# A change to a kernel

A Trainium2 kernel in raw Bass. Each change is traced through the code before it is run; then its result is given, and at the end why.

## The inputs

From the reference program:

~~~python
kernel_name = 'mk_adaln_d1_jaxref_r8_2cc42c'
~~~

The reference program's inputs, by name, type and shape:

~~~text
L0_attn_x: float32 [4, 512, 128]
L0_attn_Wq: float32 [128, 128]
L0_attn_bq: float32 [128]
L0_attn_Wk: float32 [128, 128]
L0_attn_bk: float32 [128]
L0_attn_Wv: float32 [128, 128]
L0_attn_bv: float32 [128]
L0_attn_Wo: float32 [128, 128]
L0_attn_bo: float32 [128]
L0_ffn_Wm: float32 [128, 128]
L0_ffn_bm: float32 [128]
L0_ffn_expert_emb: float32 [16, 16]
L0_ffn_W1: float32 [16, 16, 64]
L0_ffn_b1: float32 [16, 64]
L0_ffn_W2: float32 [16, 64, 16]
L0_ffn_b2: float32 [16, 16]
L0_ffn_Wo: float32 [128, 128]
L0_ffn_bo: float32 [128]
L0_c: float32 [4, 128]
L0_wmod: float32 [128, 768]
~~~

## The kernel

This version passes the check below. Parts that the changes do not touch are left out, as marked.

~~~python
from contextlib import ExitStack
import numpy as np
import concourse.bass as bass
from concourse import mybir
ALU = mybir.AluOpType
ACT = mybir.ActivationFunctionType
AX = mybir.AxisListType
BF16 = mybir.dt.bfloat16
F32 = mybir.dt.float32
P = 128
NB, T, D = 4, 512, 128
TT = T // P
NH, HS = 16, 8
NR = HS // 2
NP = NH // 2
BLK = 64
NS = T // BLK
NG = 2
GP = NP // NG
VW = P // GP
FH, FD, NE, FI = 8, 16, 16, 64
# ... lines 22 to 28 left out
PARTS_L = (0, 0, 0, 1, 1, 2)
PARTS_R = (0, 1, 2, 0, 1, 0)
NC = len(PARTS_L)
SHIFT = 6
TROWS = NC * FD + 3
# ... lines 34 to 43 left out
LN_LINKS, ROPE_LINKS, SHIFT_LINKS, NORM_LINKS, SPLIT_LINKS, ROUTE_LINKS = 7, 4, 4, 2, 3, (0, 5, 10, 14)
MAX_UNITS = [(s, k, n) for s in reversed(range(NS))
             for n in [min(GP, T // (BLK * (s + 1)))] for k in range(0, GP, n)]
# ... lines 47 to 53 stand in the diff
EH = NEP // 2
UNITS = NG * NU + len(STEPS) * EH
RING = 8
CONSUMED = NG * NS + 2 * len(STEPS)
GMS = 2 * FH
HALVES = 2 * len(STEPS)
MAXIMA = [[("max", g, u) for u in range(len(MAX_UNITS))] for g in range(NG)]
# ... lines 61 to 67 left out
TAIL_AT = {"yT": 3, "ao": 5, "x1T": 9, "tT": 10, "lg": 11, "cb0": CB0_LATE}
TAIL_ROUTE_AT = 30
PREPARE = ["xT", "ue", "uo"]
UNITS0 = [[("max", g, u) for u in range(len(MAX_UNITS))] for g in range(NG)]
# ... lines 72 to 74 left out
def slots():
    order = [("early", k) for k in range(2)]
    late = []
    for g in range(NG):
        for blk in range(NS):
            order += [("scores", g, u) for u in range(NU) if SCORE_UNITS[u][0] == blk and (g or u >= EARLY)]
            if len(late) == 2:
                order += late
                late = []
            late.append(("weigh", g, blk))
    return order
def columns_of(slot):
    if slot[0] == "early":
        return sum(columns_of(("scores", 0, u)) for u in range(EARLY // 2 * slot[1], EARLY // 2 * (slot[1] + 1)))
    if slot[0] == "scores":
# ... lines 90 to 102 left out
def opening():
    def ahead(uses):
        return [("second", use) for use in uses]
    parts = [PREPARE + ["v"] + ahead(PREPARE), ALONE]
    parts += [[use if phase == "first" else (phase, use) for uses in WOVEN.values() for phase, use in uses]]
    parts[2] += ahead(["v", ("oT", 0), ("oT", 1)])
    parts += [ahead(LEFT[:-2]), ahead(LEFT[-2:])]
# ... lines 110 to 116 left out
                last[k] = n
            uses.append(use)
    previous = [max((m for m in range(n) if banks[m] == banks[n]), default=None) for n in range(len(uses))]
# ... lines 120 to 126 stand in the diff
MISC = {("first", 0): OPENING, ("loop", 0): MIDDLE, ("loop", 1): MIDDLE,
        ("late", NB - 2): ["yT", "ao", "x1T", "tT", "lg", ("oT", 0), "wT", ("oT", 1)]
        + [use if use == "cb0" else ("tail", use) for _, use in sorted((at, use) for use, at in TAIL_AT.items())]
        + ["cb1", ("tail", "wT"), "fo"],
        ("last", NB - 1): ["cb0", "cb1", "cb1+", "fo", "fo+"]}
MISC_START, n = {}, 0
for phase, uses in MISC.items():
    MISC_START[phase] = n
    n += len(uses)
HOSTS = {"tail": ("late", NB - 2), "second": ("first", 0)}
SOFT, EXPERT = NG * NU, len(STEPS) * EH
CONSUMER = {"softmax": [u // NU * NS + SCORE_UNITS[u % NU][0] for u in range(SOFT)],
            "experts": [2 * (u // EH) + 1 for u in range(EXPERT)]}
GROUPS = {"softmax": NG * NS, "experts": 2 * len(STEPS)}
assert SOFT % RING == 0 and EXPERT % RING == 0
def softmax_at(m, turn=None):
    if turn is None and m == 0:
        return 0, 0, None
    b = m - 1 if turn is None else turn
    return UNITS * b + SOFT, CONSUMED * b + GROUPS["softmax"], "experts"
def experts_at(b, last=False):
    if last:
        return UNITS * b + SOFT, CONSUMED * b + GROUPS["softmax"], "experts"
    return UNITS * b + 2 * SOFT, CONSUMED * b + 2 * GROUPS["softmax"], "softmax"
# ... lines 151 to 153 left out
Q_BLOCKS = [[(c, a) for c in range(NC) for a in range(2) if (PARTS_L[c] == 0) == first] for first in (True, False)]
K_BLOCKS = [(c, a, j) for c, j in enumerate(PARTS_R) for a in range(2)]
STACKED = {"k_dense": 16 * NC, "q_block0": 16 * len(Q_BLOCKS[0]), "q_block1": 16 * len(Q_BLOCKS[1]), "q_dense": 16 * NC, "k_block": 32 * NC}
FROM_SCALAR = 3
ENDS = [("", slice(0, T // 2), slice(0, TT // 2)), ("+", slice(T // 2, T), slice(TT // 2, TT))]
CREDIT = {
    "misc_read": 2, "ring_read": 2, "nm_ready": NG,
    "k_dense_stacked": STACKED["k_dense"], "q_block0_stacked": 0, "q_block1_stacked": STACKED["q_block1"], "q_dense_stacked": STACKED["q_dense"],
    "k_block_stacked": 0, "shift_stacked0": 96,
    "shift_stacked1": 96, "t_stacked": 16 * NC, "gm_ready0": GMS // 2, "gm_ready1": GMS // 2, "biased": GMS // 2, "stored": 16,
}
def build(nc, x, pack_a, pack_b, pack_c, w1_rows, shift_ones, out):
    with ExitStack() as ctx:
        def sb(name, shape, dt=F32):
            return ctx.enter_context(nc.sbuf_tensor(name, shape, dt))
        big = ctx.enter_context(nc.psum_tensor("big", [P, 4, T], F32))
        misc = ctx.enter_context(nc.psum_tensor("misc", [P, 2, T], F32))
        acc = ctx.enter_context(nc.psum_tensor("acc", [P, 2, T], F32))
# ... lines 172 to 179 left out
        xs = sb("xs", [P, NB, TT, D])
# ... lines 181 to 183 left out
        minus_half = sb("minus_half", [P, TT])
# ... lines 185 to 190 left out
        modb = sb("modb", [P, 2, 6])
# ... lines 192 to 198 left out
        var = sb("var", [P, 2, TT])
        rpow = sb("rpow", [P, 2, TT])
# ... lines 201 to 203 left out
        hT = sb("hT", [P, T])
# ... lines 205 to 212 left out
        vals = sb("vals", [P, NP, NS, VW])
# ... lines 214 to 220 left out
        yT = sb("yT", [P, T])
# ... lines 222 to 228 left out
        lg = sb("lg", [P, TT * FH, NE])
# ... lines 230 to 235 left out
        wT = sb("wT", [P, T])
        gm = sb("gm", [P, GMS, T])
        combT = sb("combT", [P, 2, T])
        sums = [osb, yT]
# ... lines 240 to 280 left out
        def wait_bank_free(eng, here, name):
            if here[0] in ("first", "second"):
                before = OPENING_PREVIOUS[use_of(here, name)]
                if before is not None:
                    eng.wait_ge(s["misc_read"], before + 1 + CREDIT["misc_read"])
# ... lines 286 to 289 left out
        def wait_read(eng, here, name):
            eng.wait_ge(s["misc_read"], use_of(here, name) + 1 + CREDIT["misc_read"])
        def wait_stacked(eng, stack, b):
# ... lines 293 to 295 left out
            eng.wait_ge(s[name], b * STACKED[stack] + CREDIT[name])
        def wait_consumed(eng, phase, c):
            eng.wait_ge(s["consumed"], phase[1] + c + 1)
# ... lines 299 to 303 left out
        def wait_softmax_over(eng, m, turn=None):
            if turn is not None:
                wait_consumed(eng, softmax_at(None, turn), GROUPS["softmax"] - 1)
            elif m:
                wait_consumed(eng, softmax_at(m - 1), GROUPS["softmax"] - 1)
# ... lines 309 to 317 left out
        def shift_rows(eng, b, g, halves=range(2)):
            eng.wait_ge(s["nm_ready"], b * NG + g + 1 + CREDIT["nm_ready"])
# ... lines 320 to 337 left out
        def _(sp):
            xv = x.rearrange("b (t p) d -> p b t d", p=P)
            sp.dma_start(xs[:, 0], xv[:, 0]).then_inc(s["x0_loaded"], 16)
            sp.dma_start(cc[:, :], pack_c).then_inc(s["c_loaded"], 16)
            sp.dma_start(ca[:, :], pack_a).then_inc(s["a_loaded"], 16)
            sp.dma_start(xs[:, 1], xv[:, 1]).then_inc(s["x1_loaded"], 16)
            sp.dma_start(w1f, w1_rows).then_inc(s["w1_loaded"], 16)
            sp.dma_start(cb[:, :], pack_b).then_inc(s["b_loaded"], 16)
            for b in range(2, NB):
                sp.dma_start(xs[:, b], xv[:, b]).then_inc(s["x_loaded"], 16)
            for n in ("k_dense_stacked", "q_block1_stacked", "q_dense_stacked", "shift_stacked0", "shift_stacked1", "t_stacked", "stored"):
                sp.sem_inc(s[n], CREDIT[n])
# ... lines 350 to 366 left out
            def stack_q(b, turn=None):
                if b != 1:
                    wait_softmax_over(sp, b, turn)
                dense(q_dense_of[b], PARTS_L, 0, "q_dense_stacked")
            def stack_shift(b, groups=range(NG)):
                for g in groups:
                    shift_rows(sp, b, g, range(1 if b == g == 0 else 2))
            def stack_tokens(b):
                last = -1
                for c, j in enumerate(PARTS_L):
# ... lines 377 to 379 left out
                    sp.dma_start(tstack_of[b][FD * c:FD * c + FD, :, :], tp[j][:, :]).then_inc(s["t_stacked"], 16)
            def spread_weights(here, slots=range(GMS)):
                wait_read(sp, here, "wT")
                for n in slots:
                    h, half = weighted(n)
                    r = 32 * (h // 2) + 2 * (h % 2) + half
                    src = wT[r:r + 29:4, :].unsqueeze(1).to_broadcast([NE // 2, FD, T])
# ... lines 387 to 391 left out
            sp.wait_ge(s["cleared"], 1)
# ... lines 393 to 395 left out
            sp.wait_ge(s["cleared"], 3)
# ... lines 397 to 408 left out
            for b in range(NB - 2):
                here = ("loop", b)
# ... lines 411 to 417 left out
            here, tail = ("late", NB - 2), ("tail", NB - 1)
# ... lines 419 to 429 left out
            sp.wait_ge(s["stored"], 16 * (NB - 1 + len(ENDS)) + CREDIT["stored"])
        @block.gpsimd
        def _(pool):
# ... lines 433 to 436 left out
            pool.memset(minus_half[:, :], -0.5).then_inc(s["shapes_ready"], 1)
            pool.wait_ge(s["shapes_ready"], 1)
# ... lines 439 to 444 stand in the diff
                pool.affine_select(out=later_key[rows], in_=later_key[rows], compare_op=ALU.is_ge, fill=MASKED,
                                   base=0, pattern=[[-1, BLK]], channel_multiplier=1).then_inc(s["shapes_ready"], 1)
# ... lines 447 to 451 left out
            def mark():
                pool.tensor_tensor(marked[:, 0:1], minus_half[:, 0:1], minus_half[:, 1:2], ALU.add)\
                    .then_inc(s["marks"], 1)
            def stack_q(b):
                if b:
# ... lines 457 to 462 stand in the diff
                if b == 1:
                    wait_read(pool, ("first", 0), ("mT", 1))
                else:
                    wait_softmax_over(pool, b, turn)
                mark()
# ... lines 468 to 476 stand in the diff
                ready = s["out_gates"]
                pool.tensor_tensor(wog[:, :], B["woT"], gate[:, 0, b, :], ALU.mult).then_inc(ready, 1)
                pool.tensor_tensor(bog[:, :], B["bout"], gate[:, 0, b, :], ALU.mult).then_inc(ready, 1)
                pool.wait_ge(ready, 2 * b + 2)
                pool.tensor_tensor(xb[:, :, :], xs[:, b, :, :],
                                   bog[:, :].unsqueeze(1).to_broadcast([P, TT, D]), ALU.add).then_inc(s["xb_ready"], 1)
            def fold_experts(here):
                b = here[1]
                pool.wait_ge(s["misc_read"], MISC_START[here] + CREDIT["misc_read"])
# ... lines 486 to 489 left out
            def add_bias(here):
                b = here[1]
                wait_read(pool, here, "ao")
# ... lines 493 to 508 left out
            def sum_halves(b, heads):
                for h in heads:
                    wait_weighted(pool, b, 4 + h)
# ... lines 512 to 520 stand in the diff
            pool.wait_ge(s["qk_turned"], 3)
            stack_k(0)
            k_blocks(0, K_BLOCKS)
# ... lines 524 to 531 left out
            pool.wait_ge(s["x_loaded"], 16 * (NB - 2))
# ... lines 533 to 538 left out
            wait_read(pool, ("second", 0), LEFT[-1])
            pool.memset(tstack[96:P].rearrange("r h t -> r (h t)").bitcast(F32), BF16_ONES).then_inc(s["tokens_one"], 1)
            pool.wait_ge(s["tokens_one"], 1)
# ... lines 542 to 552 stand in the diff
            fold_experts(here)
            rsqrt(2 * NB - 2, 1)
            fold_out(NB - 1, here)
            add_bias(here)
            experts_out(NB - 2, between={5: lambda: rsqrt(2 * NB - 1, 1)})
# ... lines 558 to 562 left out
        def _(act):
            act.sem_inc(s["ring_read"], CREDIT["ring_read"])
            act.sem_inc(s["biased"], CREDIT["biased"])
            def clear(t, ready):
# ... lines 567 to 575 stand in the diff
                act.wait_ge(s["gates_filled"], 1)
                for k in range(2):
                    raw = big[:, 1 + k, :].rearrange("p (b d) -> p b d", b=NB)
# ... lines 579 to 587 left out
            def turn(b):
                for stack in ("q_block0", "q_block1", "k_block"):
                    wait_stacked(act, stack, b)
                for j in range(3):
                    wait_part(act, "rope_link", ROPE_LINKS, 1, b, j)
                    act.copy(qk_turned[j][:, :, :],
                             qk[j][:, :].rearrange("r (s q) -> r q s", q=BLK)).then_inc(s["qk_turned"], 1)
            def softmax(phase, between):
                for u in range(SOFT):
                    if u in between:
                        between[u]()
                    blk, _, n, per = SCORE_UNITS[u % NU]
                    w = per * (T - BLK * blk)
# ... lines 601 to 608 stand in the diff
                wait_read(act, here, "lg")
                act.activation(ex[:, :, :], lg_of[here[1]], ACT.Exp).then_inc(s["ex_ready"], 1)
            def load_table(func):
                act.activation(tabled[:, 0:1], minus_half[:, 0:1], func).then_inc(s["tabled"], 1)
            def add_bias(b, phase, n):
# ... lines 614 to 616 left out
                act.activation(biased[n // 2 % 2], acc[:, 1, :], ACT.Identity,
# ... lines 618 to 637 left out
            def tail_route():
                change_table(2 * NB - 2, ACT.Exp)
                route(("tail", NB - 1))
# ... lines 641 to 643 left out
            turn(0)
            stack_q_block()
            clear(tstack[:].rearrange("r p t -> r (p t)").bitcast(F32), "spare_cleared")
            clear(gm[:, GMS // 2:GMS, :].rearrange("p k t -> p (k t)"), "spare_cleared")
            take_gates()
            act.wait_ge(s["cleared"], 3)
            shift_rows(act, 0, 0, range(1, 2))
            turn(1)
# ... lines 652 to 664 stand in the diff
        @block.vector
        def _(dve):
            for n in ("misc_read", "nm_ready", "gm_ready0"):
                dve.sem_inc(s[n], CREDIT[n])
            def links(name, per, b, part=0, parts=1, first=None):
                done = [part * (per // parts) if first is None else first]
                def link(ins):
                    done[0] += 1
                    assert done[0] <= (per if first is not None else (part + 1) * (per // parts))
                    ins.then_inc(s[name], 1)
                    dve.wait_ge(s[name], b * per + done[0])
                return link
# ... lines 677 to 684 left out
            link = links("setup_link", 100, 0)
# ... lines 686 to 697 left out
            def ones_for_sums():
                dve.wait_ge(s["cleared"], 2)
                for a in range(2):
                    link(dve.memset(vals[BLK * a:BLK * a + BLK, :, :, (HS + 1) * a + HS:(HS + 1) * a + HS + 1], 1.0))
# ... lines 702 to 720 left out
            def pick_modulation(b, norm):
                dve.tensor_copy(modb[:, norm, :], mod[:, :, b]).then_inc(s["modb_ready"], 1)
            def statistics(src, b, n, norm, link):
                if b or norm:
                    pick_modulation(b, norm)
                for t in range(TT):
                    ins = dve.bn_stats(stats[:, norm, t, :], src[:, t, :])
                link(ins)
                _, mean_e, dev_e, _, mean_o, dev_o = (stats[:, norm, :, k] for k in range(6))
                link(dve.tensor_tensor(rtmp[:, norm, :], mean_e, mean_o, ALU.subtract))
                dve.tensor_tensor(mean[:, norm, :], mean_e, mean_o, ALU.add)
                link(dve.scalar_tensor_tensor(out=var[:, norm, :], in0=dev_e, scalar=EPS * D, in1=dev_o,
                                              op0=ALU.add, op1=ALU.add))
                dve.tensor_scalar(mean[:, norm, :], mean[:, norm, :], 0.5, None, ALU.mult)
                link(dve.scalar_tensor_tensor(out=rtmp[:, norm, :], in0=rtmp[:, norm, :], scalar=0.25, in1=rtmp[:, norm, :],
                                              op0=ALU.mult, op1=ALU.mult))
                dve.scalar_tensor_tensor(out=var[:, norm, :], in0=var[:, norm, :], scalar=1.0 / D, in1=rtmp[:, norm, :],
                                         op0=ALU.mult, op1=ALU.add).then_inc(s["var_ready"], 1)
            def normalise(src, n, norm, link):
                dve.wait_ge(s["var_ready"], n + 1)
                dve.wait_ge(s["pow_ready"], n + 1)
                link(dve.tensor_tensor(rtmp[:, norm, :], rpow[:, norm, :], rpow[:, norm, :], ALU.mult))
                link(dve.scalar_tensor_tensor(out=rtmp[:, norm, :], in0=rtmp[:, norm, :], scalar=-0.5, in1=var[:, norm, :],
                                              op0=ALU.mult, op1=ALU.mult))
                link(dve.scalar_tensor_tensor(out=rstd[:, norm, :], in0=rtmp[:, norm, :], scalar=1.5, in1=rpow[:, norm, :],
                                              op0=ALU.add, op1=ALU.mult))
                for t in range(TT):
                    ins = dve.tensor_scalar(xn[:, t, :], src[:, t, :], mean[:, norm, t:t + 1], rstd[:, norm, t:t + 1],
                                            ALU.subtract, ALU.mult)
                ins.then_inc(s["xn_ready"], 1)
            def modulate(norm, dst, here, unit, n):
                scale, shift = modb[:, norm, 3 * norm + 1:3 * norm + 2], modb[:, norm, 3 * norm:3 * norm + 1]
                dve.wait_ge(s["modb_ready"], n + 1)
                wait_filled(dve, here, unit)
                dve.tensor_scalar(dst[:, :], bank(here, unit), scale, shift, ALU.mult, ALU.add).then_inc(s["misc_read"], 1)
# ... lines 756 to 760 left out
            def rotate(here, b):
                link = links("rope_link", ROPE_LINKS, b)
                wait_filled(dve, here, "ue")
                dve.scalar_tensor_tensor(out=rot[:, :], in0=bank(here, "ue"), scalar=A["be"], in1=A["cos"],
                                         op0=ALU.add, op1=ALU.mult).then_inc(s["misc_read"], 1)
                wait_filled(dve, here, "uo")
                dve.scalar_tensor_tensor(out=rest[:, :], in0=bank(here, "uo"), scalar=A["bd"], in1=A["sin"],
                                         op0=ALU.add, op1=ALU.mult).then_inc(s["misc_read"], 1)
                wait_read(dve, here, "uo")
                link(dve.tensor_tensor(rot[:, :], rot[:, :], rest[:, :], ALU.subtract))
            def cut_rotated(b):
# ... lines 772 to 775 left out
                cut(rot[:, :], qk, links("rope_link", ROPE_LINKS, b, first=1), "qk_ready")
            def values(here, b, turn=None):
                wait_softmax_over(dve, b, turn)
                wait_filled(dve, here, "v")
                src = bank(here, "v").rearrange("q (s p d) -> q s p d", s=NS, p=NP)
                bv = A["bv"].rearrange("q (p a d) -> q p a d", p=NP, a=2)
                for a in range(2):
                    h = slice(BLK * a, BLK * a + BLK)
                    dst = vals[h, :, :, (HS + 1) * a:(HS + 1) * a + HS]
                    ins = dve.tensor_tensor(dst.rearrange("q p s d -> q s p d"), src[h],
                                            bv[h, :, a, :].unsqueeze(1).to_broadcast([BLK, NS, NP, HS]), ALU.add)
# ... lines 787 to 793 left out
                dve.tensor_reduce(mx[:, g, k:k + n, blk], src, AX.X, ALU.max).then_inc(s["misc_read"], 1)
# ... lines 795 to 800 left out
            def shift(here, b, g):
                link = links("shift_link", SHIFT_LINKS, b, g, NG)
                unit = ("mT", g)
                wait_filled(dve, here, unit)
                dve.wait_ge(shift_stacked[g], 96 * b + CREDIT["shift_stacked0"])
                src = bank(here, unit)[0:GP * NS, 0:P]
# ... lines 807 to 812 left out
            def divide(here, m, g):
                link = links("norm_link", NORM_LINKS, m, g, NG)
                unit = ("oT", g)
# ... lines 816 to 818 left out
                link(dve.reciprocal(rden[:, g], rows[:, :, :, HS]))
                dve.tensor_tensor(y[:, :, g], rows[:, :, :, 0:HS].rearrange("p (t k) a d -> p t k a d", k=GP),
# ... lines 821 to 826 stand in the diff
            def residual(here):
                dve.wait_ge(s["xb_ready"], here[1] + 1)
                if here[1]:
                    dve.wait_ge(s["x1b_ready"], here[1])
                wait_filled(dve, here, "ao")
                dve.tensor_tensor(x1[:].rearrange("p t d -> p (t d)"), bank(here, "ao"),
                                  xb[:].rearrange("p t d -> p (t d)"), ALU.add).then_inc(s["misc_read"], 1)
                wait_read(dve, here, "ao")
            def tokens(here):
                b = here[1]
                link = links("split_link", SPLIT_LINKS, b)
                wait_filled(dve, here, "tT")
                dve.tensor_scalar(tf[:, :], bank(here, "tT"), B["bm"], None, ALU.add).then_inc(s["misc_read"], 1)
                wait_read(dve, here, "tT")
                dve.wait_ge(s["t_stacked"], 16 * NC * b + CREDIT["t_stacked"])
                cut(tf[:, :], tp, link, "tp_ready")
            def route(here, parts=(0, 1, 2)):
                b, n = here[1], TT * FH
                lg = lg_of[b]
                def wide(t):
                    return t[:, :].unsqueeze(2).to_broadcast([P, n, NE])
                order = B["first"].unsqueeze(1).to_broadcast([P, n, NE])
                src = bank(here, "lg").rearrange("p (n e) -> p n e", e=NE)
                if 0 in parts:
                    link = route_links(b, 0)
                    wait_filled(dve, here, "lg")
                    link(dve.tensor_reduce(top[:, :], src, AX.X, ALU.max))
                    if here[0] != "tail":
                        dve.wait_ge(s["stored"], 16 * b + CREDIT["stored"])
                    dve.tensor_tensor(lg, src, wide(top), ALU.subtract).then_inc(s["misc_read"], 1)
                    wait_read(dve, here, "lg")
                    link(dve.scalar_tensor_tensor(out=first[:, :, :], in0=lg, scalar=0.0, in1=order,
                                                  op0=ALU.is_equal, op1=ALU.mult))
                    link(dve.tensor_reduce(top[:, :], first[:, :, :], AX.X, ALU.max))
                    link(dve.tensor_tensor(first[:, :, :], first[:, :, :], wide(top), ALU.is_equal))
                    link(dve.scalar_tensor_tensor(out=second[:, :, :], in0=first[:, :, :], scalar=TAKEN,
                                                  in1=lg, op0=ALU.mult, op1=ALU.add))
                if 1 in parts:
                    link = route_links(b, 1)
                    link(dve.tensor_reduce(top[:, :], second[:, :, :], AX.X, ALU.max))
                    link(dve.tensor_tensor(second[:, :, :], second[:, :, :], wide(top), ALU.is_equal))
                    link(dve.tensor_tensor(second[:, :, :], second[:, :, :], order, ALU.mult))
                    link(dve.tensor_reduce(top[:, :], second[:, :, :], AX.X, ALU.max))
                    link(dve.tensor_tensor(second[:, :, :], second[:, :, :], wide(top), ALU.is_equal))
                if 2 in parts:
                    link = route_links(b, 2)
                    link(dve.tensor_tensor(first[:, :, :], first[:, :, :], second[:, :, :], ALU.add))
                    dve.wait_ge(s["ex_ready"], b + 1)
                    link(dve.tensor_reduce(tot[:, :], ex[:, :, :], AX.X, ALU.add))
                    link(dve.reciprocal(rtot[:, :], tot[:, :]))
                    link(dve.tensor_tensor(first[:, :, :], first[:, :, :], ex[:, :, :], ALU.mult))
                    scattered = second[:, :, :].rearrange("p (q g) c -> p q (g c)", g=2)
                    scattered = scattered.rearrange("p q (e r f) -> p q r f e", r=2, f=2)
                    for r in range(2):
                        ins = dve.tensor_tensor(scattered[:, :, r], first[:, r::2, :].rearrange("p q (f e) -> p q f e", f=2),
                                          rtot[:, r::2].unsqueeze(2).unsqueeze(3).to_broadcast([P, n // 2, 2, NE // 2]), ALU.mult)
                    ins.then_inc(s["w_ready"], 1)
            def take_weights(here):
                wait_filled(dve, here, "wT")
                for k in range(GMS):
                    dve.wait_ge(w_spread[k], 16 * here[1] + 16)
                dve.tensor_copy(wT[:, :], bank(here, "wT")).then_inc(s["misc_read"], 1)
# ... lines 889 to 891 left out
                dve.tensor_copy(combT[:, k, cols], bank(here, unit)[:, cols]).then_inc(s["misc_read"], 1)
            def product(n, half, cols):
                return dve.scalar_tensor_tensor(out=gm[:, n, cols], in0=acc[:, n % 2, cols], scalar=B["b2"][:, half:half + 1],
# ... lines 895 to 900 left out
            def experts_out(here, phase, ahead=False, between={}, cb0_at=CB0_AT):
                b = here[1]
                for n in range(GMS):
# ... lines 904 to 914 left out
                    if ahead:
# ... lines 916 to 929 left out
                sum_up(here)
            for k in range(GMS):
# ... lines 932 to 938 stand in the diff
            modulation()
            pick_modulation(0, 0)
            dve.wait_ge(s["a_loaded"], 16)
# ... lines 942 to 948 stand in the diff
            normalise(xs[:, 1], 1, 0, norm_link)
# ... lines 950 to 955 stand in the diff
            maxima(here, 0, ALONE[SHIFTED:])
            for k, uses in enumerate(WOVEN.values()):
                for phase, use in uses:
                    if phase == "first":
                        maxima(here, 0, [use])
                    else:
                        maxima(ahead, 1, [use])
                if k in FOLD_AT:
                    fold_gates(FOLD_AT.index(k))
                if k == FOLD_AT[-1]:
# ... lines 966 to 992 stand in the diff
                experts_out(here, experts_at(b), ahead=True)
            here = ("late", NB - 2)
# ... lines 995 to 1011 stand in the diff
            def tail_tokens():
                modulate(1, hT2, tail, "x1T", 2 * NB - 1)
                tokens(tail)
            experts_out(here, experts_at(NB - 2), between={
                0: lambda: turn_output(tail), 2: tail_residual, 5: lambda: normalise(x1, 2 * NB - 1, 1, norm_link),
                7: tail_tokens, 9: lambda: route(tail, [0]), 11: lambda: route(tail, [1]),
                13: lambda: route(tail, [2]), GMS: lambda: take_weights(tail)}, cb0_at=CB0_LATE)
            experts_out(("last", NB - 1), experts_at(NB - 1, last=True))
        @block.tensor
        def _(pe):
# ... lines 1022 to 1042 left out
            def norm1(here, n):
                pe.wait_ge(s["xn_ready"], n + 1)
                transposed(here, "xT", [xn[:, t, :] for t in range(TT)])
            def project(here):
                wait_read(pe, here, "xT")
                for unit, w in (("ue", "we"), ("uo", "wd")):
                    wait_bank_free(pe, here, unit)
                    filled(matmul(bank(here, unit), A[w], hT[:, :]))
            def values(here):
                wait_bank_free(pe, here, "v")
                half = D // 2
                for blk in range(NS):
                    for a in range(2):
                        ins = matmul(bank(here, "v")[BLK * a:BLK * a + BLK, half * blk:half * blk + half],
                                     hT[:, BLK * blk:BLK * blk + BLK], A["wv"][:, half * a:half * a + half])
                filled(ins)
            def blocks(stack, p, blk):
                return stack[:, p, :, :].rearrange("r a t -> r (a t)")[:, blk:2 * T:NS]
            def maxima(here, uses):
# ... lines 1062 to 1065 left out
                for use in uses:
# ... lines 1067 to 1069 left out
                    if use[0] == "mT":
                        wait_read(pe, here, ("max", g, len(MAX_UNITS) - 1))
                        filled(pe.transpose(dst[0:GP * NS, 0:P], mx[:, g].rearrange("p k s -> p (k s)"), ident[:, :]))
# ... lines 1073 to 1082 left out
            def scores(m, phase, u):
# ... lines 1084 to 1096 left out
            def weigh(m, phase, g, blk):
                units = [u for u in range(NU) if SCORE_UNITS[u][0] == blk]
                pe.wait_ge(s["ring_read"], phase[0] + g * NU + units[-1] + 1 + CREDIT["ring_read"])
                w = T - BLK * blk
                if g == 0 and blk == 0 and m < len(LAST_IN_ACC):
                    pe.wait_ge(s["misc_read"], LAST_IN_ACC[m] + 1 + CREDIT["misc_read"])
                if blk == 0 and phase[2]:
                    pe.wait_ge(s["acc_read"], NG * m)
# ... lines 1105 to 1111 left out
            def sums_out(here, m, g):
                pe.wait_ge(s["acc_read"], NG * m + g + 1)
                transposed(here, ("oT", g), [sums[g][:, P * t:P * t + P] for t in range(TT)])
            def early_scores(m, phase, k):
                if k == 0:
                    wait_stacked(pe, "q_dense", m + 1)
                    wait_stacked(pe, "k_block", m + 1)
                    pe.wait_ge(shift_stacked[0], 96 * (m + 1) + CREDIT["shift_stacked0"])
                for u in range(EARLY // 2 * k, EARLY // 2 * (k + 1)):
                    scores(m, phase, u)
            def softmax(m, phase, between):
                late = []
                for g in range(NG):
                    if g:
                        pe.wait_ge(shift_stacked[g], 96 * (m + 1) + CREDIT["shift_stacked0"])
                    for blk in range(NS):
                        for u in range(NU):
                            if SCORE_UNITS[u][0] == blk and (g or u >= EARLY):
                                scores(m, phase, g * NU + u)
                                if ("scores", g, u) in between:
                                    between["scores", g, u]()
                        if len(late) == 2:
                            for was in late:
                                weigh(m, phase, *was)
                                if ("weigh", *was) in between:
                                    between["weigh", *was]()
                            late = []
                        late.append((g, blk))
                        if (g, blk) in between:
                            between[g, blk]()
                for g, blk in late:
                    weigh(m, phase, g, blk)
            def turn_output(here):
                transposed(here, "yT", [y[:, t].rearrange("p g k a d -> p (g k a d)") for t in range(TT)])
            def project_out(here):
                wait_bank_free(pe, here, "ao")
                wait_read(pe, here, "yT")
                pe.wait_ge(s["out_gates"], 2 * here[1] + 2)
                for t in range(TT):
                    ins = matmul(bank(here, "ao")[:, D * t:D * t + D], yT_of[here[1]][:, P * t:P * t + P], wog[:, :])
                filled(ins)
            def turn_residual(here, n):
                pe.wait_ge(s["xn_ready"], n + 1)
                transposed(here, "x1T", [xn[:, t, :] for t in range(TT)])
            def tokens(here):
                wait_bank_free(pe, here, "tT")
                wait_read(pe, here, "x1T")
                filled(matmul(bank(here, "tT"), B["wm"], hT2[:, :]))
            def logits(here):
                wait_bank_free(pe, here, "lg")
                wait_read(pe, here, "tT")
                for t in range(TT):
                    ins = matmul(bank(here, "lg")[:, P * t:P * t + P], tf[:, P * t:P * t + P], B["emb"])
                filled(ins)
            def routed(here):
                pe.wait_ge(s["w_ready"], here[1] + 1)
                transposed(here, "wT", [second[:, FH * t:FH * t + FH, :].rearrange("p h e -> p (h e)") for t in range(TT)])
# ... lines 1169 to 1176 left out
            def outputs(b, phase, sums_read, step, k):
# ... lines 1178 to 1181 left out
                pe.wait_ge(s["ring_read"], phase[0] + u0 + EH + CREDIT["ring_read"] + (1 if halved else 0))
                pe.wait_ge(s["acc_read"], sums_read)
                wait_taken(pe, b, n - 2)
                for e in range(EH):
                    ins = matmul(acc[HR * e:HR * e + HR, n % 2, :], w2[:, EH * half + e, :],
# ... lines 1187 to 1217 left out
            def wait_tokens(b):
                pe.wait_ge(s["w1_ready"], 1)
                pe.wait_ge(s["tokens_one"], 1)
                pe.wait_ge(s["t_stacked"], 16 * NC * (b + 1) + CREDIT["t_stacked"])
            def experts(here, phase, sums_read, ahead=False, next_sums=None, begun=0, between={}, before_fo=(), cb0_at=CB0_AT):
# ... lines 1223 to 1225 left out
                for t in range(begun, HALVES + 2):
                    step, k = t // 2, t % 2
                    units = CHUNKS[t - 1] if t >= 3 and ahead else []
# ... lines 1229 to 1232 left out
                        hidden(b, phase, step, 2 * k + 1)
                    maxima(here, units[1:2])
# ... lines 1235 to 1248 stand in the diff
                            wait_stacked(pe, "k_dense", b + 3)
                            wait_stacked(pe, "q_block0", b + 3)
# ... lines 1251 to 1256 left out
                    if t == CB1_EARLY and not ahead:
# ... lines 1258 to 1268 left out
                if ahead:
                    maxima(here, CHUNKS[HALVES + 1])
                    early_scores(b + 2, softmax_at(None, b + 1), 0)
                    combine(here, 1, 0)
                combine(here, 1, 1)
                if ahead:
                    early_scores(b + 2, softmax_at(None, b + 1), 1)
# ... lines 1276 to 1279 left out
            norm1(here, 0)
            pe.wait_ge(s["a_loaded"], 16)
            project(here)
# ... lines 1283 to 1285 left out
            ahead = ("second", 0)
            norm1(ahead, 1)
            project(ahead)
# ... lines 1289 to 1293 left out
            def woven(slot):
                def step():
# ... lines 1296 to 1299 left out
                    maxima(ahead, [use for phase, use in WOVEN[slot] if phase == "second"])
                return step
            for k in range(2):
                early_scores(0, softmax_at(0), k)
                woven(("early", k))()
            softmax(0, softmax_at(0), {slot: woven(slot) for slot in WOVEN})
            values(ahead)
            pe.wait_ge(s["ones_loaded"], 32)
            early_scores(1, softmax_at(1), 0)
            for g in range(NG):
                sums_out(ahead, 0, g)
            maxima(ahead, LEFT[:4])
            early_scores(1, softmax_at(1), 1)
            maxima(ahead, LEFT[4:])
# ... lines 1314 to 1329 stand in the diff
                turn_output(tail)
            def tail_begin():
# ... lines 1332 to 1334 left out
            def tail_go_on():
                for e in range(2, EH):
                    hidden(NB - 1, last, 0, e)
                routed(tail)
            experts(here, experts_at(NB - 2), NG * NB, next_sums=NB - 1, between={
                TAIL_AT["yT"]: tail_output, TAIL_AT["ao"]: lambda: project_out(tail),
                TAIL_AT["x1T"]: lambda: turn_residual(tail, 2 * NB - 1), TAIL_AT["tT"]: lambda: tokens(tail),
                TAIL_AT["lg"]: lambda: logits(tail)}, before_fo=(tail_begin, tail_go_on), cb0_at=CB0_LATE)
            experts(("last", NB - 1), last, NG * NB, begun=2)
def lay_out(i):
# ... lines 1345 to 1390 left out
    return {
# ... lines 1392 to 1395 left out
        "w1_rows": np.concatenate([w1] * NC + [b1] * 3 + [np.zeros((P - TROWS, NE * FI), f)], 0),
# ... lines 1397 to 1410 left out
~~~

## The check

Each version is built for the chip and then run in the instruction-level simulator with its race detector on. The run must end, and the outputs must be finite and agree with the reference within bounds. A version can fail by a data race, a semaphore race, a deadlock, NaN or inf, wrong values, a read of memory that it has not written, or a refusal by the build. The simulator fills memory that was never written with NaN and refuses most reads of bytes that still belong to an earlier tile. The race detector takes semaphore waits and drains, with what follows from them, as order. Queue order serves between TensorE's matmuls and transposes, except in the row-tile case below; on another engine it does not order a compute instruction's write after an earlier compute instruction's read, whatever the distance. It also counts as data races, when nothing orders them, two engines on one PSUM bank and 32-partition quadrant, reads included; two matmuls from different row tiles of one tiling mode into one bank and quadrant; and two Pool instructions in which different Q7 cores both read or both write the same 16 partitions, the cores being counted from each operand's start partition. A wait on an engine's compute instruction covers its earlier compute instructions. Most reads of SBUF or PSUM bytes last written under another tensor's name are refused, padding included.

## Change 1, to the kernel above

~~~diff
--- before.py
+++ after.py
@@ -47,7 +47,7 @@
 SCORE_UNITS = [(s, 2 * k, 2, 1) for s in range(4) for k in range(2)] + [
     (4, 0, GP, 2), (5, 0, GP, 2), (6, 0, GP, GP), (7, 0, GP, GP)]
 NU = len(SCORE_UNITS)
-TURN_AT, ROUTE_AT = 16, 20
+TURN_AT, SUM_AT, ROUTE_AT = 16, 18, 20
 EARLY = 4
 SHARED = NB - 1
 STEPS = [(2 * q + hp, half) for q in range(FH // 4) for half in range(2) for hp in range(2)]
@@ -120,7 +120,7 @@
     return uses, banks, previous, [last[1], last[3]]
 FOLD_AT, CUT_AT = [12, 15], [18, 21, 24, 27]
 OPENING, OPENING_BANK, OPENING_PREVIOUS, LAST_IN_ACC = opening()
-MIDDLE = ["yT", "ao"] + PREPARE + ["x1T", "tT", "lg", ("oT", 0), "wT", ("oT", 1), "v"]
+MIDDLE = ["yT", "xT", "ao", "ue", "uo", "x1T", "tT", "lg", ("oT", 0), "wT", ("oT", 1), "v"]
 for t in range(2, HALVES + 2):
     MIDDLE += ["cb0"] * (t == CB0_AT) + CHUNKS[t]
 MIDDLE += ["cb1", "fo"]
@@ -439,6 +439,10 @@
             for t in (ident, identb):
                 pool.affine_select(out=t[:, :], in_=t[:, :], compare_op=ALU.not_equal, fill=1.0, base=0,
                                    pattern=[[-1, P]], channel_multiplier=1).then_inc(s["shapes_ready"], 1)
+            def rsqrt(n, norm):
+                pool.wait_ge(s["var_ready"], n + 1)
+                pool.tensor_tensor(rpow[:, norm, :], var[:, norm, :], minus_half[:, :], ALU.pow).then_inc(s["pow_ready"], 1)
+            rsqrt(0, 0)
             for h in range(2):
                 rows = slice(BLK * h, BLK * h + BLK)
                 pool.wait_ge(s["shapes_ready"], 3 + 2 * h)
@@ -457,6 +461,8 @@
                     pool.wait_ge(s["marks"], 2 * b)
                 pool.wait_ge(s["qk_turned"], 3 * b + 1)
                 mark()
+                if b > 1:
+                    pool.wait_ge(s["t_stacked"], 16 * NC * (b - 1) + CREDIT["t_stacked"])
                 query_blocks(pool, b, Q_BLOCKS[0], "q_block0")
             def stack_k(b, turn=None):
                 pool.wait_ge(s["marks"], 2 * b + 1)
@@ -468,9 +474,6 @@
             def k_blocks(b, blocks):
                 for c, a, j in blocks:
                     block_diagonal(pool, k_block_of[b], c, a, j, 64, "k_block")
-            def rsqrt(n, norm):
-                pool.wait_ge(s["var_ready"], n + 1)
-                pool.tensor_tensor(rpow[:, norm, :], var[:, norm, :], minus_half[:, :], ALU.pow).then_inc(s["pow_ready"], 1)
             def fold_out(b, here=None):
                 if here:
                     wait_read(pool, here, "ao")
@@ -512,9 +515,9 @@
                     pool.tensor_tensor(gm[:, h, :], gm[:, h, :], gm[:, 4 + h, :], ALU.add).then_inc(s["summed"], 1)
                     pool.wait_ge(s["summed"], 4 * b + h + 1)
             pool.sem_inc(s["gm_ready1"], CREDIT["gm_ready1"])
-            rsqrt(0, 0)
             rsqrt(1, 0)
             stack_q(0)
+            rsqrt(2, 0)
             pool.wait_ge(s["ones_loaded"], 16)
             for stack in ("q_block0", "q_block1"):
                 wait_stacked(pool, stack, 1)
@@ -542,11 +545,12 @@
             for b in range(NB - 2):
                 here = ("loop", b)
                 fold_experts(here)
-                rsqrt(2 * b + 2, 0)
                 rsqrt(2 * b + 3, 1)
                 fold_out(b + 1, here)
                 add_bias(here)
                 stack_q(b + 2)
+                if b + 3 < NB:
+                    rsqrt(2 * b + 4, 0)
                 stack_k(b + 2, b)
                 experts_out(b, K_BLOCKS)
             here = ("late", NB - 2)
@@ -567,9 +571,9 @@
                 act.copy(t, nought[:, 0:1].to_broadcast([P, t.shape[1]])).then_inc(s[ready], 1)
             act.wait_ge(s["nought_ready"], 1)
             clear(dense1[:].rearrange("r p t -> r (p t)").bitcast(F32), "cleared")
-            clear(vals[:].rearrange("q p s w -> q (p s w)"), "cleared")
             act.wait_ge(s["c_loaded"], 16)
             act.activation(sil[:, 0, :], C["cT"], ACT.Exp, scale=-1.0).then_inc(s["exp_ready"], 1)
+            clear(vals[:].rearrange("q p s w -> q (p s w)"), "cleared")
             clear(dense0[:].rearrange("r p t -> r (p t)").bitcast(F32), "cleared")
             clear(block1[:].rearrange("r p a t -> r (p a t)").bitcast(F32), "k_block_cleared")
             def take_gates():
@@ -601,8 +605,8 @@
                     src = big[:, 2 * (u % 2):2 * (u % 2) + n // per, 0:w]
                     dst = ring[:, u % RING, 0:w * (n // per)].rearrange("p (k w) -> p k w", w=w)
                     transform("softmax", phase, u, src, dst, ACT.Exp, SCALE)
-            def take_sums(phase):
-                for g in range(NG):
+            def take_sums(phase, groups=range(NG)):
+                for g in groups:
                     wait_consumed(act, phase, NS * g + NS - 1)
                     act.copy(sums[g][:, :], acc[:, g, :]).then_inc(s["acc_read"], 1)
             def route(here):
@@ -652,13 +656,13 @@
             softmax(softmax_at(0), {})
             take_sums(softmax_at(0))
             for b in range(NB - 2):
-                softmax(softmax_at(None, b), {TURN_AT: lambda: turn(b + 2), ROUTE_AT: lambda: route(("loop", b))})
-                take_sums(softmax_at(None, b))
+                softmax(softmax_at(None, b), {TURN_AT: lambda: turn(b + 2), SUM_AT: lambda: take_sums(softmax_at(None, b), [0]),
+                                              ROUTE_AT: lambda: route(("loop", b))})
                 change_table(2 * b + 1, ACT.Gelu)
                 experts(b, experts_at(b))
                 change_table(2 * b + 2, ACT.Exp)
-            softmax(softmax_at(NB - 1), {ROUTE_AT: lambda: route(("late", NB - 2))})
-            take_sums(softmax_at(NB - 1))
+            softmax(softmax_at(NB - 1), {SUM_AT: lambda: take_sums(softmax_at(NB - 1), [0]),
+                                         ROUTE_AT: lambda: route(("late", NB - 2))})
             change_table(2 * NB - 3, ACT.Gelu)
             experts(NB - 2, experts_at(NB - 2), {TAIL_ROUTE_AT: tail_route})
             experts(NB - 1, experts_at(NB - 1, last=True))
@@ -821,6 +825,9 @@
                                   rden[:, g].rearrange("p (t k) a -> p t k a", k=GP).unsqueeze(4)
                                   .to_broadcast([P, TT, GP, 2, HS]),
                                   ALU.mult).then_inc(s["misc_read"], 1)
+            def take_sum(m):
+                wait_consumed(dve, softmax_at(m), NG * NS - 1)
+                dve.tensor_copy(sums[1][:, :], acc[:, 1, :]).then_inc(s["acc_read"], 1)
             def turn_output(here):
                 wait_filled(dve, here, "yT")
                 dve.tensor_copy(yT_of[here[1]], bank(here, "yT")).then_inc(s["misc_read"], 1)
@@ -932,7 +939,7 @@
                 dve.sem_inc(w_spread[k], 16)
             here, ahead = ("first", 0), ("second", 0)
             dve.wait_ge(s["x0_loaded"], 16)
-            norm_link = links("ln_link", LN_LINKS, 0)
+            norm_link = links("ln_link", 2 * NB * LN_LINKS, 0)
             statistics(xs[:, 0], 0, 0, 0, norm_link)
             silu()
             normalise(xs[:, 0], 0, 0, norm_link)
@@ -942,7 +949,6 @@
             modulate(0, hT, here, "xT", 0)
             wait_read(dve, here, "xT")
             dve.wait_ge(s["x1_loaded"], 16)
-            norm_link = links("ln_link", LN_LINKS, 1)
             statistics(xs[:, 1], 1, 1, 0, norm_link)
             rotate(here, 0)
             cut_rotated(0)
@@ -950,6 +956,9 @@
             ones_for_sums()
             values(here, 0)
             modulate(0, hT, ahead, "xT", 1)
+            wait_read(dve, ahead, "xT")
+            dve.wait_ge(s["x_loaded"], 16 * (NB - 2))
+            statistics(xs[:, 2], 2, 2, 0, norm_link)
             rotate(ahead, 1)
             maxima(here, 0, ALONE[:SHIFTED])
             cut_rotated(1)
@@ -966,27 +975,29 @@
                     dve.sem_inc(s["gates_filled"], 1)
                 if k in CUT_AT:
                     cut_weights(CUT_AT.index(k))
-            dve.wait_ge(s["x_loaded"], 16 * (NB - 2))
             values(ahead, 1)
             divide(ahead, 0, 0)
             divide(ahead, 0, 1)
+            normalise(xs[:, 2], 2, 0, norm_link)
             maxima(ahead, 1, LEFT)
             for b in range(NB - 2):
                 here = ("loop", b)
                 turn_output(here)
-                norm_link = links("ln_link", 2 * LN_LINKS, b + 1)
-                statistics(xs[:, b + 2], b + 2, 2 * b + 2, 0, norm_link)
+                modulate(0, hT, here, "xT", 2 * b + 2)
                 residual(here)
                 statistics(x1, b, 2 * b + 3, 1, norm_link)
-                normalise(xs[:, b + 2], 2 * b + 2, 0, norm_link)
-                modulate(0, hT, here, "xT", 2 * b + 2)
+                rotate(here, b + 2)
                 normalise(x1, 2 * b + 3, 1, norm_link)
-                rotate(here, b + 2)
                 cut_rotated(b + 2)
                 modulate(1, hT2, here, "x1T", 2 * b + 3)
                 tokens(here)
                 route(here)
+                if b + 3 < NB:
+                    statistics(xs[:, b + 3], b + 3, 2 * b + 4, 0, norm_link)
                 divide(here, b + 1, 0)
+                if b + 3 < NB:
+                    normalise(xs[:, b + 3], 2 * b + 4, 0, norm_link)
+                take_sum(b + 1)
                 take_weights(here)
                 divide(here, b + 1, 1)
                 values(here, b + 2, b)
@@ -995,17 +1006,16 @@
             turn_output(here)
             dve.memset(dense0[96:P].rearrange("r h t -> r (h t)").bitcast(F32), BF16_ONES).then_inc(s["tail_ones"], 1)
             residual(here)
-            norm_link = links("ln_link", LN_LINKS, 2 * NB - 2)
             statistics(x1, NB - 2, 2 * NB - 2, 1, norm_link)
             normalise(x1, 2 * NB - 2, 1, norm_link)
             modulate(1, hT2, here, "x1T", 2 * NB - 2)
             tokens(here)
             route(here)
             divide(here, NB - 1, 0)
+            take_sum(NB - 1)
             take_weights(here)
             divide(here, NB - 1, 1)
             tail = ("tail", NB - 1)
-            norm_link = links("ln_link", LN_LINKS, 2 * NB - 1)
             def tail_residual():
                 residual(tail)
                 statistics(x1, NB - 1, 2 * NB - 1, 1, norm_link)
@@ -1235,14 +1245,13 @@
                     if t >= 3:
                         outputs(b, phase, sums_read, step - 1, k)
                     maxima(here, units[2:])
-                    if t == 0 and next_sums is not None:
-                        sums_out(here, next_sums, 0)
+                    if t == 0:
+                        routed(here)
+                    if t == 1 and next_sums is not None:
+                        sums_out(here, next_sums, 1)
                     if t == 2 and begun:
                         outputs(b, phase, sums_read, 0, 0)
                     elif t == 2:
-                        routed(here)
-                        if next_sums is not None:
-                            sums_out(here, next_sums, 1)
                         if ahead:
                             values(here)
                             pe.wait_ge(s["rows_cleared"], 1)
@@ -1314,16 +1323,21 @@
             for b in range(NB - 2):
                 here = ("loop", b)
                 turn_output(here)
+                norm1(here, 2 * b + 2)
+                def first_links():
+                    project_out(here)
+                    project(here)
                 softmax(b + 1, softmax_at(None, b), {
-                    (0, 0): lambda: project_out(here), (0, 3): lambda: norm1(here, 2 * b + 2),
-                    (0, 4): lambda: project(here), (0, 6): lambda: turn_residual(here, 2 * b + 3),
-                    (1, 1): lambda: tokens(here), (1, 2): lambda: logits(here)})
+                    ("scores", 0, EARLY): first_links, (0, 5): lambda: turn_residual(here, 2 * b + 3),
+                    (0, 6): lambda: tokens(here), ("scores", 1, 1): lambda: logits(here),
+                    (1, 5): lambda: sums_out(here, b + 1, 0)})
                 experts(here, experts_at(b), NG * b + 2 * NG, ahead=True, next_sums=b + 1)
             here = ("late", NB - 2)
             turn_output(here)
             softmax(NB - 1, softmax_at(NB - 1), {
-                (0, 0): lambda: project_out(here), (0, 5): lambda: turn_residual(here, 2 * NB - 2),
-                (1, 0): lambda: tokens(here), (1, 1): lambda: logits(here)})
+                ("scores", 0, EARLY): lambda: project_out(here), ("scores", 0, 10): lambda: turn_residual(here, 2 * NB - 2),
+                (0, 7): lambda: tokens(here), ("scores", 1, 1): lambda: logits(here),
+                (1, 5): lambda: sums_out(here, NB - 1, 0)})
             tail, last = ("tail", NB - 1), experts_at(NB - 1, last=True)
             def tail_output():
                 wait_read(pe, here, ("oT", 1))
~~~

### Trace

1. The hunks, in diff order.
 - Constants: adds `SUM_AT = 18`.
 - `MIDDLE`: reordered to yT, xT, ao, ue, uo, x1T, tT, lg, oT0, wT, oT1, v.
 - Pool: `rsqrt` is defined earlier and `rsqrt(0, 0)` moves among the mask instructions. `stack_q` gains a `t_stacked` wait for b > 1. `rsqrt(2, 0)` follows `stack_q(0)`, and in the loop `rsqrt(2 * b + 4, 0)` follows `stack_q(b + 2)`.
 - ACT: the `vals` clear moves behind the Exp. `take_sums` takes groups; group 0 is copied at unit 18.
 - DVE: `take_sum` copies `acc[:, 1]` into `sums[1]` and increments `acc_read`. There is one `norm_link` for all norms, and the norm-0 statistics and normalise run a batch ahead.
 - PE: `routed` at t = 0, `sums_out(…, 1)` at t = 1, `sums_out(…, 0)` at slot (1, 5); other slots move.

2. Use order in misc. PE in the loop: yT, xT (`norm1` before the softmax), ao, ue, uo (`first_links`), x1T at (0, 5), tT at (0, 6), lg at ("scores", 1, 1), oT0 at (1, 5), wT at t = 0, oT1 at t = 1, v at t = 2. This equals the new `MIDDLE`. DVE reads: `turn_output`, `modulate`, `residual`, `rotate`, `modulate(1…)`, `tokens`, `route`, `divide 0`, `take_weights`, `divide 1`, `values`: the same order. The late list yT, ao, x1T, tT, lg, oT0, wT, oT1 also matches both engines. For `("last", NB - 1)` the loop begins at 2, so neither t = 0 nor t = 1 runs; `tail_go_on` still calls `routed(tail)`. No count shifts.

3. Are the slot keys reached? `NU` is 8 + 4 = 12, `EARLY` is 4, so in group 0 units 4 to 11 are issued inside `softmax`. Keys ("scores", 0, 4), ("scores", 0, 10), ("scores", 1, 1), (0, 5), (0, 6), (0, 7) and (1, 5) all exist. Each runs once.

4. `acc_read` now has two incrementing engines. Can a wait be met by the wrong one? For m = 0 ACT makes both increments, giving 2. For m = 1 ACT increments at unit 18, giving 3, and DVE in `take_sum(1)` gives 4. DVE first waits for consumed group NG·NS − 1. PE's last weigh waits `ring_read` for unit 23, an ACT instruction issued after the group-0 copy, and a wait covers its engine's earlier ones. So DVE's increment follows ACT's. For m = 2, ACT's group-0 copy waits on weighs that followed `pe.wait_ge(s["acc_read"], NG * m)` = 4, DVE's increment included. The increments form a chain; `sums_out` waiting for 2m + 1 can be met only by ACT's. The same holds for m = 3, ending at 8 = `NG * NB`.

5. Does the early ACT copy at unit 18 ever wait on itself? Pairs of weighs flush at blk 2, 4, 6, then (0, 6) and (0, 7) flush at (1, 0), after scores units 12 and 13. They need ring units up to 11, which precede unit 18 on ACT. So group 0 is complete without unit 18. At (1, 5), PE has issued scores up to unit 21 and waits for the copy before unit 18: already reachable. ACT's unit 20 waits for lg to be read; PE fills lg at unit 13 of the softmax. No cycle is formed.

6. PSUM banks. ACT reads `acc[:, 0, :]` while PE weighs group 1 into `acc[:, 1, :]`. One `[P, T]` fp32 row is 512 × 4 = 2 KiB, one bank each under the Trainium skill's PSUM page, so they do not collide. DVE reads bank 1 after group 1's last weigh; `outputs` waits `sums_read` = 2b + 4 before writing either bank, which needs both copies.

7. `sums[1]` is `yT`. Is it overwritten while `project_out` reads it? `residual` waits for ao to be filled, which follows those matmuls, and `take_sum` is later on DVE. After `take_sum`, `sums_out(…, 1)` reads it, and `divide 1` waits for that before the next `turn_output`. `osb` is rewritten by ACT only after weighs that PE issued behind the previous `sums_out`. Closed.

8. Norm numbering. `var_ready` order on DVE: 0 (xs0), 1 (xs1), 2 (xs2), 3 (x1 of 0), 4 (xs3), 5 (x1 of 1), 6, 7. Pool: 0, 1, 2, then b = 0 gives 3 and 4, b = 1 gives 5 only since `b + 3 < NB` fails, then 6 and 7. They agree. `modb_ready` follows the same order. Links: 4 in `statistics`, 3 in `normalise`, 7 × 8 = 56 = `2 * NB * LN_LINKS`, so the assertion holds and each wait names the running total.

9. Shared norm buffers. `statistics(xs[:, 2])` rewrites `modb[:, 0]`; the new `wait_read(dve, ahead, "xT")` covers the preceding modulate. Its write to `mean[:, 0]` follows the batch-1 `normalise`, which is covered because modulate waited for a PE transpose that had waited on `xn_ready`. `rsqrt(2)` writes `rpow[:, 0]` after `var_ready` 3, issued after DVE's linked reads of the old value. `normalise(xs[:, 2])` writes `xn` after batch 1's xT was filled. In the loop, xT is modulated before `normalise(x1)`, and x1T before `normalise(xs[:, b + 3])`. No `xn` overwrite precedes its transposes.

10. `hT` is now rewritten at the loop's start. The last reader is PE `values`; DVE's `values(ahead, 1)` or `values(here, b + 2, b)` waits for that bank to be filled, earlier on DVE. Closed. The xs reads for batches 2 and 3 come after the `x_loaded` wait of 32, which moved ahead of them.

11. Pool waits. `rsqrt(0, 0)` needs only xs0 and `minus_half`, set before under `shapes_ready` 1; DVE's statistics on xs0 use no mask. `rsqrt(2, 0)` needs DVE past `modulate(…, ahead, "xT", 1)`, whose `normalise` needs `rsqrt(1, 0)`, earlier on Pool. The printed DVE steps between ask nothing of later Pool work.

12. Loop cycle question: DVE `normalise(xs3)` waits on Pool `rsqrt(4)`, behind `stack_q(2)`, behind `t_stacked` ≥ 16·NC + credit. That count comes from SP's `stack_tokens(0)`, fed by DVE `tokens`, which stands before `route` and the statistics. `mark()` comes before the new wait. SP's loop order (lines 411 to 417) is left out; if SP waits there for softmax's end first, the printed softmax needs lg read but nothing behind `rsqrt(4)`. No cycle is shown.

13. PE at uo may need ao read: `residual` uses `xb_ready` from a `fold_out` of the previous trip and `x1b_ready` from the earlier `add_bias`. Both precede. The `vals` clear stays second in `cleared` (dense1, vals, dense0), so `ones_for_sums` with its wait for 2 still holds.

14. The riskiest new access is DVE's copy into `yT` together with its increment of a semaphore shared with ACT; it is closed by `wait_consumed(dve, softmax_at(m), NG * NS - 1)` and PE's `ring_read` wait. The remaining doubt is SP's unprinted order against the new `t_stacked` wait. The printed lines point to a pass.

Verdict before the run: it passes the check (chance of passing: 84 in 100).

### Result

The version passed the check. It also gave the right result on a Trainium2 chip.

## Why change 1 passed

A near version failed with a data race:

~~~text
RaceCondition: Single-core race (core 0)
WRITE(modb) without proper synchronization with prior op READ(modb) which is DVE instruction #56, but this WRITE is only synchronized with DVE instructions through #53.
Prior Instruction I-1692 : DVE TensorScalarPtr wait:S[misc_filled]>=5 out=[dt.float32@hT_set:[[512, 128], [1, 512]]] in=[dt.float32@misc_set:[[1024, 128], [1, 512]], dt.float32@modb_set+1:[[12, 128], [1, 1]], dt.float32@modb_set:[[12, 128], [1, 1]]] op0=AluOpType.mult reverse0=False op1=AluOpType.add reverse1=False apply_transpose=False is_tensor_scalar_addr=False is_scalar_tensor_tensor=False is_tensor_tensor_scan=False negate_second_output=False  update:S[misc_read]++1
[cut]
~~~

From that version to this one:

~~~diff
--- before.py
+++ after.py
@@ -957,4 +957,5 @@
             values(here, 0)
             modulate(0, hT, ahead, "xT", 1)
+            wait_read(dve, ahead, "xT")
             dve.wait_ge(s["x_loaded"], 16 * (NB - 2))
             statistics(xs[:, 2], 2, 2, 0, norm_link)
~~~

The place that could most easily have broken is `modb[:, 0]`. The change moves the batch-2 norm ahead, so `statistics(xs[:, 2], 2, 2, 0, norm_link)` now follows almost directly on `modulate(0, hT, ahead, "xT", 1)`. That `modulate` reads scale and shift from `modb[:, 0]`; `statistics` begins with `pick_modulation`, whose `tensor_copy` rewrites `modb[:, 0]`. Both are DVE instructions, and the check states that queue order on such an engine does not order a write after an earlier read.

The added `wait_read(dve, ahead, "xT")` waits on `misc_read`, which the `modulate` itself increments, so the reader has completed before the copy is issued. The near version differs only by that line. Its message names a WRITE of `modb` against a READ by a DVE `TensorScalarPtr` that writes `hT`, takes two `modb` scalars and updates `misc_read`: this is the `modulate`. The write was ordered only through DVE instruction #53, the read being #56. The `x_loaded` wait between them says nothing about DVE. The message cuts off the writer; it is likely the `tensor_copy` of `pick_modulation(2, 0)`.

In the loop, later waits such as those of `tokens` and `route` stand between `modulate` and the next norm-0 `statistics`. The rule comes from the check's text, and the message confirms it.

The trace in hindsight. The forecast was right. Step 9 decided it: it named the rewrite of `modb[:, 0]` and the new `wait_read` that covers it. Step 14 ranked another access, the copy into `yT`, as riskiest, though the near run broke at `modb`.

Step 5 stands: at (1, 5) the units of group 1 through block 5 are 0 to 9, and 12 + 9 = 21, as the trace says, and its flush count is right too.

Step 12 rested on left-out SP lines; the pass settles that doubt for the simulator. The chip run gave the right result as well.

To carry over. When a norm is moved ahead on the Vector engine, check each small operand tile that it rewrites against the last instruction reading it on that same engine, and look for something that covers that reader: a wait on its own increment or on that of a later compute instruction of the engine, directly or through another engine, or a drain.
